# A change to a kernel

A Trainium2 kernel in raw Bass. Each change is traced through the code before it is run; then its result is given, and at the end why.

## The inputs

From the reference program:

~~~python
kernel_name = 'mk_adaln_ffn_d1_seqx_r8_3a8685'
~~~

The reference program's inputs, by name, type and shape:

~~~text
x: float32 [32, 32, 512]
itok_B_0_23: int32 [32]
L0_cond_W: float32 [512, 512]
L0_cond_b: float32 [512]
L0_cond_lora_As: float32 [32, 512, 16]
L0_cond_lora_Bs: float32 [32, 16, 512]
L0_ffn_router_w: float32 [512, 16]
L0_ffn_router_b: float32 [16]
L0_ffn_router_bias: float32 [16]
L0_ffn_ew1: float32 [16, 512, 128]
L0_ffn_eb1: float32 [16, 128]
L0_ffn_ew2: float32 [16, 512, 128]
L0_ffn_eb2: float32 [16, 128]
L0_ffn_ew3: float32 [16, 128, 512]
L0_ffn_eb3: float32 [16, 512]
L0_ffn_sw1: float32 [512, 256]
L0_ffn_sb1: float32 [256]
L0_ffn_sw2: float32 [512, 256]
L0_ffn_sb2: float32 [256]
L0_ffn_sw3: float32 [256, 512]
L0_ffn_sb3: float32 [512]
~~~

## The kernel

This version passes the check below. Parts that the changes do not touch are left out, as marked.

~~~python
from contextlib import ExitStack
import concourse.bass as bass
from concourse import mybir
# ... lines 4 to 9 stand in the diff
P = 128
SEQS, SEQ_LEN, DIM = 32, 32, 512
T = SEQS * SEQ_LEN
TILES = T // P
KC = DIM // P
SLOTS, RANK = 32, 16
LORA_SCALE = 32 / RANK
SEQ_PER_GROUP = P // RANK
GROUPS_L = SEQS * RANK // P
# ... lines 19 to 24 stand in the diff
W12 = KC * 2 * INTER
IC = SHARED // P
HALF = T // 2
XCHUNKS = GROUPS_L + 1
WARM_UP = 16
SHARED_OUT = TILES - 1
BIG = 3.0e38
UNROLL = 4
XT_RING = 4
EXPERTS_PER_LOAD = 4
ARENA_KIB = 180
LOOP_END = BLOCKS - BLOCKS % UNROLL
# ... lines 37 to 42 stand in the diff
    xt_rows = nc.dram_tensor("xt_rows", (T, DIM), F32, kind="Internal").ap()
    y_rows = nc.dram_tensor("y_rows", (K * T + BLOCKS * P, DIM), F32, kind="Internal").ap()
    with ExitStack() as ctx:
        def sb(name, shape, dt=F32):
            return ctx.enter_context(nc.sbuf_tensor(name, shape, dt))
        def sem(name):
            return ctx.enter_context(nc.semaphore(name))
        bank = [ctx.enter_context(nc.psum_tensor(f"bank{i}", [P, 512], F32)) for i in range(8)]
# ... lines 51 to 54 left out
        rb_sb = sb("rb_sb", [P, E])
        rbias_sb = sb("rbias_sb", [P, E])
        sb12_sb = sb("sb12_sb", [P, 2, IC])
# ... lines 58 to 66 left out
        yg_sb = at(0, "yg_sb", [P, TILES, K, DIM])
# ... lines 68 to 75 left out
        x_sb = at(112, "x_sb", [P, TILES, DIM])
# ... lines 77 to 83 left out
        sw3_raw = at(144, "sw3_raw", [P, IC, DIM])
        sw3_split = at(148, "sw3_h", [P, IC, DIM], F32R), at(144, "sw3_l", [P, IC, DIM], F32R)
# ... lines 86 to 89 left out
        onehot_off = at(152, "onehot_off", [P, K * TILES, P], F32R)
        hsT_sb = at(160, "hsT_sb", [P, IC, T])
        hsT_split = at(152, "hsT_h", [P, IC, T], F32R), at(160, "hsT_l", [P, IC, T], F32R)
        blk_tok = at(168, "blk_tok", [P, K * TILES, BPAD], F32R)
        blk_hit = at(172, "blk_hit", [P, K * TILES, BPAD])
        selpos = at(170, "selpos", [P, K, TILES, E])
        xg_sb = at(168, "xg_sb", [P, 4, DIM])
# ... lines 97 to 115 stand in the diff
        lora_row = sb("lora_row", [P, GROUPS_L], I32)
        lg = sb("lg", [P, TILES, E])
        lgs = sb("lgs", [P, TILES, E])
# ... lines 119 to 139 stand in the diff
        eid_f = sb("eid_f", [1, BPAD])
        top_f = sb("top_f", [1, 1])
        nused = sb("nused", [1, 1], I32)
        ngroups = sb("ngroups", [1, 1], I32)
        nused_even = sb("nused_even", [1, 1], I32)
        even16 = sb("even16", [1, 1])
# ... lines 146 to 157 stand in the diff
        slot_no = sb("slot_no", [P, BPAD])
        seq_in, small_in, x_in, b12_in, sw3_in = (
            sem("seq_in"), sem("small_in"), sem("x_in"), sem("b12_in"), sem("sw3_in"))
        condW_in = [sem(f"condW_in{k}") for k in range(KC)]
        xT_in = [sem(f"xT_in{c}") for c in range(XCHUNKS)]
        sw12_in, experts_in = sem("sw12_in"), sem("experts_in")
        lora_in = [sem(f"lora_in{g}") for g in range(GROUPS_L)]
        condW_hi, condW_done, rw_hi, rw_done = sem("condW_hi"), sem("condW_done"), sem("rw_hi"), sem("rw_done")
        xT_hi, xT_done, sw12_hi, sw12_done = sem("xT_hi"), sem("xT_done"), sem("sw12_hi"), sem("sw12_done")
        loraA_hi, loraA_done, loraB_hi, loraB_done = (
            sem("loraA_hi"), sem("loraA_done"), sem("loraB_hi"), sem("loraB_done"))
        lhT_hi, lhT_done, xtT_hi, xtT_done = sem("lhT_hi"), sem("lhT_done"), sem("xtT_hi"), sem("xtT_done")
        pool_step, consts_ready, consts_f = sem("pool_step"), sem("consts_ready"), sem("consts_f")
        lora_row_ready = sem("lora_row_ready")
        loraA_turned, lh_done, lh_masked = sem("loraA_turned"), sem("lh_done"), sem("lh_masked")
# ... lines 173 to 180 stand in the diff
            sem("left_ready"), sem("blk_hit_ready"), sem("blk_tok_ready"), sem("slot_row_ready"))
        slot_tok_ready, eid_ready, gate_ready, gateT_done, gateT_copied = (
            sem("slot_tok_ready"), sem("eid_ready"), sem("gate_ready"), sem("gateT_done"), sem("gateT_copied"))
        sh_gate_done, sh_up_done, sh_silu, sh_hidden = (
            sem("sh_gate_done"), sem("sh_up_done"), sem("sh_silu"), sem("sh_hidden"))
        gathered = [sem(f"gathered{s}") for s in range(4)]
        xg_turned, xgT_copied, a_done, pre_ready, act_ready, h_ready = (
            sem("xg_turned"), sem("xgT_copied"), sem("a_done"), sem("pre_ready"), sem("act_ready"), sem("h_ready"))
        h_turned, hT_copied, y_done, y_copied = sem("h_turned"), sem("hT_copied"), sem("y_done"), sem("y_copied")
        y_scattered = [sem(f"y_scattered{s}") for s in range(2)]
        shared_done, acc_shared, y_in = sem("shared_done"), sem("acc_shared"), [sem(f"y_in{i}") for i in range(TILES)]
        acc_done, out_stored = sem("acc_done"), sem("out_stored")
        def xt_place(i):
            return xt_ring[i % XT_RING // 2][:, i % 2, :]
# ... lines 195 to 201 stand in the diff
            return eng.value_load(eid[0:1, LOOP_AT:LOOP_AT + 1], min_val=FULL - UNROLL, max_val=LOOP_END - UNROLL)
        def blocks_left(eng):
            return eng.value_load(eid[0:1, LEFT_AT:LEFT_AT + 1], min_val=0, max_val=DRAINED)
        def each_group(eng, first, top, group):
# ... lines 206 to 221 left out
        def xT_chunk(c):
            return (0, slice(c * P, (c + 1) * P)) if c < 2 else (c - 1, slice(0, GT))
# ... lines 224 to 226 left out
        def _(sp):
# ... lines 228 to 242 left out
            sp.dma_start(rb_sb[:], router_b.partition_broadcast(P)).then_inc(small_in, 16)
            sp.dma_start(rbias_sb[:], router_bias.partition_broadcast(P)).then_inc(small_in, 16)
# ... lines 245 to 260 left out
            sp.wait_ge(sh_up_done, IC)
            sp.dma_start(b12_sb[:], b12.partition_broadcast(P)).then_inc(b12_in, 16)
            sp.wait_ge(sh_up_done, 2 * IC)
            for i in range(TILES):
                sp.wait_ge(y_copied, UNROLL + i)
                sp.dma_start(x_sb[:, i, :], x[i * P:(i + 1) * P, :]).then_inc(x_in, 16)
            sp.wait_ge(slot_row_ready, 1)
            even = sp.value_load(eid[0:1, EVEN_AT:EVEN_AT + 1], min_val=16 * FULL // 2, max_val=16 * (BLOCKS + 1) // 2)
            odd = sp.value_load(eid[0:1, ODD_AT:ODD_AT + 1], min_val=16 * FULL // 2, max_val=16 * BLOCKS // 2)
# ... lines 270 to 274 left out
            for i in range(TILES):
                sp.dma_start(yg_sb[:, i], y_rows[0:K * T, :].rearrange("(k i p) d -> i p k d", k=K, p=P)[i]
                             ).then_inc(y_in[i], 16)
            for n in range(TILES):
                i = out_order[n]
                sp.wait_ge(acc_done, n + 1)
                sp.dma_start(out[i * P:(i + 1) * P, :], x_sb[:, i, :]).then_inc(out_stored, 16)
            sp.wait_ge(out_stored, 16 * TILES)
        @block.gpsimd
        def _(pool):
            pool.iota(part_i[:], pattern=[[0, 1]], base=0, channel_multiplier=1).then_inc(consts_ready, 1)
            pool.iota(cols_i[:], pattern=[[1, P]], base=0, channel_multiplier=0).then_inc(consts_ready, 1)
            pool.iota(slot_no_i[:], pattern=[[P, BPAD]], base=0, channel_multiplier=1).then_inc(consts_ready, 1)
            pool.memset(ident[:], 0.0).then_inc(pool_step, 1)
# ... lines 289 to 302 stand in the diff
            def gather_lora(g):
                if g >= 2:
                    pool.wait_ge(loraA_turned, g - 1)
                    pool.wait_ge(loraB_done, g - 1)
                pool.indirect_dma_start(lora_raw[:, g % 2, :], None, lora,
                                        bass.IndirectOffsetOnAxis(ap=lora_row[:, g:g + 1], axis=0)).then_inc(lora_in[g], 16)
# ... lines 309 to 326 stand in the diff
                pool.wait_ge(xt_stored[s], 16 * TILES // XT_RING)
            def gather(b):
                if b >= 4:
                    pool.wait_ge(xg_turned, b - 3)
# ... lines 331 to 358 left out
            for i in range(SHARED_OUT):
                pool.wait_ge(scaled, K * (i + 1))
                pool.tensor_tensor(yg_sb[:, i, 0, :], yg_sb[:, i, 0, :], yg_sb[:, i, 1, :], ALU.add).then_inc(pair_added, 1)
        @block.scalar
        def _(act):
# ... lines 364 to 370 left out
            def hi_lora(g):
# ... lines 372 to 374 left out
                act.copy(loraA_split[0][:, g % 2], bank[5][:].rearrange("p (k r) -> p k r", k=KC)).then_inc(loraA_hi, 1)
# ... lines 376 to 381 left out
                    act.wait_ge(cond_done, 2 * g)
                act.copy(lhT_split[0][:], lhT_sb[:]).then_inc(lhT_hi, 1)
            def hi_xtT(i):
                act.wait_ge(xt_turned, i + 1)
# ... lines 386 to 391 stand in the diff
                hi_condW(k)
            hi_xT(1)
            hi_xT(2)
            hi_lora(0)
            hi_lhT(0)
            for i in range(TILES):
# ... lines 398 to 403 stand in the diff
                if i % 2 == 0 and g + 2 < XCHUNKS:
                    hi_xT(g + 2)
                if i == 1:
                    load_experts(act, 0, E // 2, w12_sb, w12)
                if i in (3, 4):
# ... lines 409 to 419 stand in the diff
                act.activation(sg_sb[:, u % 2, :], hidden_bank(u, 0)[:], ACT.Silu,
                               bias=sb12_sb[:, 0, u % IC:u % IC + 1]).then_inc(sh_silu, 1)
            def hi_hs(u):
# ... lines 423 to 428 stand in the diff
            for s in range(2):
# ... lines 430 to 437 stand in the diff
            def copy_xgT(b, s):
                act.wait_ge(xg_turned, b + 1)
                act.copy(xgT_sb[:, s % 2], bank[s % 2][:].rearrange("p (k t) -> p k t", k=KC)).then_inc(xgT_copied, 1)
# ... lines 441 to 443 left out
            def copy_hT(b, s):
                act.wait_ge(h_turned, b + 1)
                act.copy(hT_sb[:, s % 2, :], bank[4][:, 0:P]).then_inc(hT_copied, 1)
            def steps(b, s):
                copy_hT(b, s)
# ... lines 449 to 455 stand in the diff
            def group(b):
                for s in range(UNROLL):
                    steps(b + s, s)
# ... lines 459 to 464 left out
                        silu(top + (UNROLL + s + 1), s + 1)
            each_group(act, 0, top, group)
            drained(act, drain)
# ... lines 468 to 474 stand in the diff
            made = [0]
            def then(ins):
# ... lines 477 to 486 stand in the diff
            dve.wait_ge(seq_in, 16)
            then(dve.tensor_copy(slot_f[:], slot_i[:]))
            then(dve.tensor_scalar(slot_f2[:], slot_f[:], float(RANK), None, ALU.mult))
# ... lines 490 to 497 stand in the diff
            def lo_condW(k):
                dve.wait_ge(condW_hi, k + 1)
                rest(condW_split[1][:, k, :], condW_raw[:, k, :], condW_split[0][:, k, :], condW_done)
# ... lines 501 to 505 left out
            def lo_lora(g):
                dve.wait_ge(loraA_hi, g + 1)
                rest(loraA_split[1][:, g % 2], bank[5][:].rearrange("p (k r) -> p k r", k=KC),
# ... lines 509 to 511 left out
            def mask_lh(g):
                dve.wait_ge(lh_done, g + 1)
                dve.tensor_tensor(lhT_sb[:], bank[4][:, 0:GT], lmask[:].rearrange("p q r -> p (q r)"), ALU.mult
                                  ).then_inc(lh_masked, 1)
                dve.wait_ge(lhT_hi, g + 1)
                rest(lhT_split[1][:], lhT_sb[:], lhT_split[0][:], lhT_done)
            def lo_xtT(i):
                dve.wait_ge(xtT_hi, i + 1)
# ... lines 520 to 525 stand in the diff
                lo_condW(k)
            lo_xT(1)
            lo_xT(2)
            lo_lora(0)
            dve.wait_ge(consts_ready, 5)
# ... lines 531 to 534 left out
            rest(rw_split[:, :, 1, :], rw_raw[:], rw_split[:, :, 0, :], rw_done)
            for i in range(TILES):
                dve.wait_ge(cond_done, i + 1)
# ... lines 538 to 543 stand in the diff
                if i % 2 == 1 and g < GROUPS_L:
                    mask_lh(g)
                lo_xtT(i)
# ... lines 547 to 551 left out
            def hidden(u):
                dve.wait_ge(sh_up_done, u + 1)
                dve.wait_ge(sh_silu, u + 1)
                n, c = u // IC, u % IC
# ... lines 556 to 612 stand in the diff
            dve.tensor_tensor(blk_hit[:], blk_i[:].unsqueeze(2).to_broadcast([P, NJ, BPAD]),
                              cols_i[:, 0:BPAD].unsqueeze(1).to_broadcast([P, NJ, BPAD]), ALU.is_equal).then_inc(blk_hit_ready, 1)
            for j in range(0, NJ, NJ // 2):
# ... lines 616 to 634 stand in the diff
            then(dve.tensor_scalar(eid[0:1, LOOP_AT:LOOP_AT + 1], top_f[:], float(UNROLL), None, ALU.subtract))
            then(dve.tensor_scalar(eid[:, 0:BPAD], eid_f[:], float(E - 1), None, ALU.min))
            dve.wait_ge(left_ready, 1)
            dve.engine_nop().then_inc(eid_ready, 1)
            then(dve.tensor_scalar(slot_f32, slot_pair[:], float(K * T), None, ALU.add))
            then(dve.tensor_scalar(slot_empty, slot_pair[:], 0.0, None, ALU.is_equal))
            then(dve.tensor_tensor(slot_empty, slot_empty, slot_no[:], ALU.mult))
            then(dve.tensor_tensor(slot_row[:], slot_f32, slot_empty, ALU.add))
            then(dve.tensor_scalar(nused_even[:], nused[:], -2, None, ALU.bitwise_and))
# ... lines 644 to 651 stand in the diff
                dve.wait_ge(a_done, b + 1)
                dve.tensor_tensor(pre_sb[:, s % 2, :], bank[2 + s % 2][:, 0:2 * INTER],
                                  b12_sb[:, bass.ds(e * (2 * INTER), 2 * INTER)], ALU.add).then_inc(pre_ready, 1)
            def times_up(b, s):
                dve.wait_ge(act_ready, b + 1)
                dve.tensor_tensor(h_sb[:, s % 2, :], gl_sb[:, s % 2, :], pre_sb[:, s % 2, INTER:], ALU.mult).then_inc(h_ready, 1)
            def copy_y(b, s):
# ... lines 659 to 661 left out
                dve.tensor_copy(y_sb[:, s % 2, :], bank[5 + s % 2][:]).then_inc(y_copied, 1)
            add_bias(0, 0)
            times_up(0, 0)
            for b in range(UNROLL):
# ... lines 666 to 669 left out
                n, c = b // IC, b % IC
                unit = (slice(None), c, slice(n * HALF, (n + 1) * HALF))
                rest(hsT_split[1][unit], hsT_sb[unit], hsT_split[0][unit], hs_done)
                if b < IC:
# ... lines 674 to 690 left out
            def add_shared(i):
                dve.wait_ge(shared_done, i + 1)
                dve.tensor_tensor(x_sb[:, i, :], x_sb[:, i, :], shared_bank(i)[:], ALU.add).then_inc(acc_shared, 1)
            def add_experts(i):
                if i < SHARED_OUT:
                    dve.wait_ge(pair_added, i + 1)
                    dve.wait_ge(acc_shared, i + 1)
                    dve.tensor_tensor(x_sb[:, i, :], x_sb[:, i, :], yg_sb[:, i, 0, :], ALU.add).then_inc(acc_done, 1)
                    return
                dve.wait_ge(y_in[i], 16)
# ... lines 701 to 707 stand in the diff
                ins.then_inc(acc_done, 1)
            for i in range(TILES):
                add_shared(i)
# ... lines 711 to 722 left out
        def _(pe):
            def product(out, a, b, start, stop):
                for n, (p, q) in enumerate(((0, 0), (0, 1), (1, 0))):
                    mm = pe.matmul(out, a[p], b[q], start=(start and n == 0), stop=(stop and n == 2))
                return mm
# ... lines 728 to 739 left out
            def turn_lora(g):
                pe.wait_ge(lora_in[g], 16)
                for k in range(KC):
                    mm = pe.transpose(bank[5][:, k * P:(k + 1) * P], lora_raw[:, g % 2, k * P:(k + 1) * P], ident[:])
                mm.then_inc(loraA_turned, 1)
            def lora_h(g):
                pe.wait_ge(loraA_done, g + 1)
                pe.wait_ge(xT_done, g + 2)
                for k in range(KC):
                    mm = product(bank[4][:, 0:GT], [part[:, g % 2, k, :] for part in loraA_split],
                                 [part[:, k, :] for part in xT_split[g]],
                                 start=(k == 0), stop=(k == KC - 1))
                mm.then_inc(lh_done, 1)
# ... lines 753 to 759 left out
            def turn_xt(i):
                pe.wait_ge(xt_ready, i + 1)
                if i >= 2:
                    pe.wait_ge(xtT_done, i - 1)
                for k in range(KC):
                    mm = pe.transpose(bank[2 + i % 2][:, k * P:(k + 1) * P], xt_place(i)[:, k * P:(k + 1) * P], ident[:])
                mm.then_inc(xt_turned, 1)
            def logits(i):
                pe.wait_ge(xtT_done, i + 1)
                n, t = i * P // HALF, i * P % HALF
                hi, lo = xtT_split[n]
                for k in range(KC):
                    pe.matmul(bank[6][:, 2 * i * E:2 * (i + 1) * E], hi[:, k, t:t + P],
# ... lines 773 to 785 stand in the diff
                    if last == KC:
                        mm.then_inc((sh_gate_done, sh_up_done)[m], 1)
            pe.wait_ge(consts_ready, 4)
            for _ in range(WARM_UP):
                pe.transpose(bank[7][:, 0:P], ident[:], ident[:])
# ... lines 791 to 795 left out
            for i in range(TILES):
# ... lines 797 to 804 left out
                if i >= TILES - 2:
                    shared_up(0, (0,), (i - TILES + 2) * KC // 2, (i - TILES + 3) * KC // 2)
# ... lines 807 to 814 left out
                    pe.wait_ge(rw_done, 1)
                if i >= 1:
                    logits(i - 1)
# ... lines 818 to 837 stand in the diff
                    pe.wait_ge(onehots_ready, j // TILES + 1)
# ... lines 839 to 848 stand in the diff
                    mm.then_inc(gateT_done, 1)
            def turn_xg(b, s):
                pe.wait_ge(gathered[s % 4], ((b - s % 4) + 4) * 4)
                for k in range(KC):
                    mm = pe.transpose(bank[s % 2][:, k * P:(k + 1) * P], xg_sb[:, s % 4, k * P:(k + 1) * P], ident[:])
                mm.then_inc(xg_turned, 1)
            def expert_of(b):
                return pe.value_load(eid[0:1, bass.ds(b, 1)], min_val=0, max_val=E - 1)
            def up(b, s, e, first, last):
                if first == 0:
                    pe.wait_ge(xgT_copied, b + 1)
                for k in range(first, last):
                    mm = pe.matmul(bank[2 + s % 2][:, 0:2 * INTER], xgT_sb[:, s % 2, k, :],
                                   w12_sb[:, bass.ds(e * W12 + k * 2 * INTER, 2 * INTER)],
                                   start=(k == 0), stop=(k == KC - 1))
                if last == KC:
                    mm.then_inc(a_done, 1)
            def turn_h(b, s):
                pe.wait_ge(h_ready, b + 1)
                pe.transpose(bank[4][:, 0:P], h_sb[:, s % 2, :], ident[:]).then_inc(h_turned, 1)
            def down(b, s):
                e = expert_of(b)
# ... lines 871 to 873 left out
                pe.matmul(bank[5 + s % 2][:], hT_sb[:, s % 2, :], w3_sb[:, bass.ds(e * DIM, DIM)],
                          start=True, stop=True).then_inc(y_done, 1)
            def steps(b, s):
                e = expert_of(b + 1)
                up(b + 1, s + 1, e, 0, KC // 2)
                turn_h(b, s)
# ... lines 880 to 893 stand in the diff
            def group(b):
                for s in range(UNROLL):
                    steps(b + s, s)
            def drain(n):
                for s in range(n):
                    b = top + (UNROLL + s)
                    if s + 1 < n:
                        e = expert_of(b + 1)
                        up(b + 1, s + 1, e, 0, KC // 2)
                    turn_h(b, s)
                    if s + 2 < n:
                        turn_xg(b + 2, s + 2)
                    if s + 1 < n:
                        up(b + 1, s + 1, e, KC // 2, KC)
# ... lines 908 to 915 left out
            pe.wait_ge(sw3_done, IC)
            pe.wait_ge(hs_done, 2 * IC)
            for i in range(TILES):
                if i >= 4:
                    pe.wait_ge(acc_shared, i - 3)
                for c in range(IC):
# ... lines 922 to 925 left out
def kernel(x, itok_B_0_23, L0_cond_W, L0_cond_b, L0_cond_lora_As, L0_cond_lora_Bs, L0_ffn_router_w,
# ... lines 927 to 934 left out
    xf = np.asarray(x).reshape(T, DIM)
    w12 = np.concatenate([np.asarray(L0_ffn_ew1), np.asarray(L0_ffn_ew2)], axis=-1)
    w12 = w12.reshape(E, KC, P, 2 * INTER).transpose(0, 2, 1, 3).reshape(E, P, W12)
    laid = {
        "x": xf,
        "xT": xf.T.reshape(KC, P, T),
        "seq_slot": np.repeat(np.asarray(itok_B_0_23), RANK).reshape(GROUPS_L, P).T,
        "condWT": np.asarray(L0_cond_W).T.reshape(KC, P, DIM),
# ... lines 943 to 953 left out
        "sb12": np.stack([np.asarray(L0_ffn_sb1).reshape(IC, P).T, np.asarray(L0_ffn_sb2).reshape(IC, P).T], axis=1),
# ... lines 955 to 962 left out
    args.append(nc.dram_tensor("out_0", (T, DIM), F32, kind="ExternalOutput").ap())
# ... lines 964 to 966 left out
~~~

## The check

Each version is built for the chip and then run in the instruction-level simulator with its race detector on. The run must end, and the outputs must be finite and agree with the reference within bounds. A version can fail by a data race, a semaphore race, a deadlock, NaN or inf, wrong values, a read of memory that it has not written, or a refusal by the build. The simulator fills memory that was never written with NaN and refuses most reads of bytes that still belong to an earlier tile.

## Change 1, to the kernel above

~~~diff
--- before.py
+++ after.py
@@ -4,6 +4,8 @@
 F32 = mybir.dt.float32
 F32R = mybir.dt.float32r
 I32 = mybir.dt.int32
+U32 = mybir.dt.uint32
+BF16 = mybir.dt.bfloat16
 ALU = mybir.AluOpType
 ACT = mybir.ActivationFunctionType
 AX = mybir.AxisListType
@@ -19,6 +21,8 @@
 GT = T // GROUPS_L
 E, INTER, SHARED = 16, 128, 256
 GROUPS, PER_GROUP, LIM, K = 4, 4, 2, 2
+PAIRS = 4
+TOP = 8
 BLOCKS = (K * T + E * (P - 1)) // P
 FULL = K * T // P
 BPAD = 32
@@ -37,6 +41,7 @@
 DRAINED = BLOCKS - LOOP_END
 LOOP_AT, LEFT_AT, EVEN_AT, ODD_AT = range(BPAD, BPAD + 4)
 assert E // 2 == TILES == 2 * GROUPS_L
+assert K <= LIM and 2 * PAIRS == TILES and P == 1 << 7
 assert LOOP_END == 28 and DRAINED == UNROLL - 1 == 3 and FULL % UNROLL == 0
 def program(nc, x, xT, seq_slot, condWT, cond_b, lora, router_w, router_b, router_bias,
             w12, b12, w3, b3s, sw12, sb12, sw3, out):
@@ -97,19 +102,16 @@
         sg_sb = at(176, "sg_sb", [P, 2, HALF])
         ident = sb("ident", [P, P])
         ones = sb("ones", [P, P])
-        upper_r = sb("upper_r", [P, P], F32R)
-        ones_r = sb("ones_r", [P, P], F32R)
+        upper_b = sb("upper_b", [P, P], BF16)
+        ones_b = sb("ones_b", [P, P], BF16)
         lmask = sb("lmask", [P, SEQ_PER_GROUP, SEQ_LEN])
         tri16 = sb("tri16", [P, E, E])
-        tri4 = sb("tri4", [P, GROUPS, GROUPS])
         cols_i = sb("cols_i", [P, P], I32)
         cols = sb("cols", [P, P])
         part_i = sb("part_i", [P, 1], I32)
         part16_i = sb("part16_i", [P, 1], I32)
         part16 = sb("part16", [P, 1])
         slot_no_i = sb("slot_no_i", [P, BPAD], I32)
-        thr = sb("thr", [P, TILES])
-        desc = sb("desc", [P, E])
         slot_i = sb("slot_i", [P, GROUPS_L], I32)
         slot_f = sb("slot_f", [P, GROUPS_L])
         slot_f2 = sb("slot_f2", [P, GROUPS_L])
@@ -119,21 +121,18 @@
         ex = sb("ex", [P, TILES, E])
         sc = sb("sc", [P, TILES, E])
         sc1 = sb("sc1", [P, TILES, E])
+        best = sb("best", [P, TILES, TOP])
+        best_at = sb("best_at", [P, TILES, TOP], U32)
         tmp = sb("tmp", [P, TILES, E])
         red = sb("red", [P, TILES])
         red2 = sb("red2", [P, TILES])
-        gmax = sb("gmax", [P, TILES, GROUPS])
-        gcmp = sb("gcmp", [P, TILES, GROUPS, GROUPS])
-        geq = sb("geq", [P, TILES, GROUPS, GROUPS])
-        gpen = sb("gpen", [P, TILES, GROUPS])
         sel = sb("sel", [P, K, TILES, E])
-        val = sb("val", [P, K, TILES])
-        chosen = sb("chosen", [P, TILES, E], F32R)
+        chosen = sb("chosen", [P, TILES, E], BF16)
         gate = sb("gate", [P, TILES, E + 1])
         gateT = sb("gateT", [E + 1, T])
-        cnt = sb("cnt", [P, E])
+        padded_i = sb("padded_i", [P, E], I32)
+        padded = sb("padded", [P, E], I32)
         ncmp = sb("ncmp", [P, E, E])
-        nblk = sb("nblk", [P, E])
         base = sb("base", [P, E])
         ends = sb("ends", [P, E])
         ecmp = condb_sb[0:1, :].rearrange("p (b e) -> p b e", e=E)
@@ -146,12 +145,12 @@
         eid = sb("eid", [1, BPAD + 4], I32)
         rows_stored = sem("rows_stored")
         rank = lgs
-        pos = sb("pos", [P, K * TILES])
         pos_i = sb("pos_i", [P, K * TILES], I32)
         off_i = sb("off_i", [P, K * TILES], I32)
         blk_i = sb("blk_i", [P, K * TILES], I32)
         spent = ex[:].rearrange("p i e -> p (i e)")
-        slot_f32, slot_empty, pair_row = spent[:, 0:BPAD], spent[:, BPAD:2 * BPAD], spent[:, 2 * BPAD:2 * BPAD + K * TILES]
+        slot_f32, slot_empty = spent[:, 0:BPAD], spent[:, BPAD:2 * BPAD]
+        pair_row = sb("pair_row", [P, K * TILES])
         slot_pair = sb("slot_pair", [P, BPAD], I32)
         slot_tok = sb("slot_tok", [P, BPAD], I32)
         slot_row = sb("slot_row", [P, BPAD], I32)
@@ -173,8 +172,8 @@
         cond_done, xt_ready, xt_turned = sem("cond_done"), sem("xt_ready"), sem("xt_turned")
         xt_stored = [sem(f"xt_stored{s}") for s in range(XT_RING)]
         logits_done, shifted, exp_done, dve_step = sem("logits_done"), sem("shifted"), sem("exp_done"), sem("dve_step")
-        chosen_ready, ranks_done, onehots_ready, slots_done = (
-            sem("chosen_ready"), sem("ranks_done"), sem("onehots_ready"), sem("slots_done"))
+        chosen_ready, counts_done, ranks_done, onehots_ready, slots_done = (
+            sem("chosen_ready"), sem("counts_done"), sem("ranks_done"), sem("onehots_ready"), sem("slots_done"))
         hs_hi, hs_done, sw3_hi, sw3_done = sem("hs_hi"), sem("hs_done"), sem("sw3_hi"), sem("sw3_done")
         ahead_read, scaled, pair_added = sem("ahead_read"), sem("scaled"), sem("pair_added")
         left_ready, blk_hit_ready, blk_tok_ready, slot_row_ready = (
@@ -195,7 +194,7 @@
         def cond_bank(i):
             return bank[(0, 1, 7)[i % 3]]
         def hidden_bank(u, m):
-            return bank[((7, 0), (2, 3), (1, 5), (7, 0))[u][m]]
+            return bank[((7, 0), (2, 3), (1, 5), (7, 6))[u][m]]
         def shared_bank(i):
             return bank[(7, 0, 1, 2)[i % 4]]
         def last_group(eng):
@@ -289,14 +288,13 @@
             pool.memset(lmask[:], LORA_SCALE).then_inc(pool_step, 1)
             pool.memset(ones[:], 1.0).then_inc(pool_step, 1)
             pool.memset(tri16[:], 1.0).then_inc(pool_step, 1)
-            pool.memset(tri4[:], 1.0).then_inc(pool_step, 1)
-            pool.wait_ge(pool_step, 5)
+            pool.wait_ge(pool_step, 4)
             pool.affine_select(out=ident[:], in_=ident[:], compare_op=ALU.not_equal, fill=1.0, base=0,
                                pattern=[[-1, P]], channel_multiplier=1).then_inc(consts_ready, 1)
             pool.affine_select(out=lmask[:], in_=lmask[:], compare_op=ALU.is_ge, fill=0.0, base=0,
                                pattern=[[-RANK, SEQ_PER_GROUP], [0, SEQ_LEN]],
                                channel_multiplier=1).then_inc(pool_step, 1)
-            pool.wait_ge(pool_step, 6)
+            pool.wait_ge(pool_step, 5)
             pool.affine_select(out=lmask[:], in_=lmask[:], compare_op=ALU.is_ge, fill=0.0, base=RANK - 1,
                                pattern=[[RANK, SEQ_PER_GROUP], [0, SEQ_LEN]],
                                channel_multiplier=-1).then_inc(consts_ready, 1)
@@ -309,18 +307,16 @@
             pool.wait_ge(lora_row_ready, 1)
             gather_lora(0)
             gather_lora(1)
-            pool.affine_select(out=upper_r[:], in_=ones[:], compare_op=ALU.is_gt, fill=0.0, base=0,
+            pool.affine_select(out=upper_b[:], in_=ones[:], compare_op=ALU.is_gt, fill=0.0, base=0,
                                pattern=[[1, P]], channel_multiplier=-1).then_inc(consts_ready, 1)
-            pool.tensor_copy(ones_r[:], ones[:]).then_inc(consts_ready, 1)
+            pool.tensor_copy(ones_b[:], ones[:]).then_inc(consts_ready, 1)
             pool.affine_select(out=tri16[:], in_=tri16[:], compare_op=ALU.is_gt, fill=0.0, base=0,
                                pattern=[[1, E], [-1, E]], channel_multiplier=0).then_inc(consts_ready, 1)
-            pool.affine_select(out=tri4[:], in_=tri4[:], compare_op=ALU.is_gt, fill=0.0, base=0,
-                               pattern=[[1, GROUPS], [-1, GROUPS]], channel_multiplier=0).then_inc(consts_ready, 1)
             gather_lora(2)
             gather_lora(3)
             by_block = [P, K * TILES, BPAD]
             pool.wait_ge(blk_hit_ready, 1)
-            pool.tensor_tensor(blk_tok[:], blk_hit[:], pair_row.unsqueeze(2).to_broadcast(by_block), ALU.mult
+            pool.tensor_tensor(blk_tok[:], blk_hit[:], pair_row[:].unsqueeze(2).to_broadcast(by_block), ALU.mult
                                ).then_inc(blk_tok_ready, 1)
             pool.wait_ge(slot_tok_ready, 1)
             for s in range(XT_RING):
@@ -386,6 +382,10 @@
                 n, t = i * P // HALF, i * P % HALF
                 act.copy(xtT_split[n][0][:, :, t:t + P],
                          bank[2 + i % 2][:].rearrange("p (k t) -> p k t", k=KC)).then_inc(xtT_hi, 1)
+            def exps(q):
+                tiles = slice(2 * q, 2 * q + 2)
+                act.wait_ge(shifted, q + 1)
+                act.activation(ex[:, tiles], lgs[:, tiles], ACT.Exp).then_inc(exp_done, 1)
             hi_condW(0)
             hi_xT(0)
             for k in range(1, KC):
@@ -398,6 +398,8 @@
                 g = i // 2 + 1
                 if i % 2 == 0 and g < GROUPS_L:
                     hi_lora(g)
+                if i in (3, 5, 7):
+                    exps((i - 3) // 2)
                 if i % 2 == 1 and g < GROUPS_L:
                     hi_lhT(g)
                 hi_xtT(i)
@@ -409,11 +411,10 @@
                     if i == 3:
                         act.wait_ge(sw12_in, 16)
                     act.copy(sw12_split[0][:, i - 3], sw12_raw[:, i - 3]).then_inc(sw12_hi, 1)
-            act.wait_ge(shifted, 1)
-            act.activation(ex[:], lgs[:], ACT.Exp).then_inc(exp_done, 1)
+            exps(PAIRS - 1)
             for s in range(2, XT_RING):
                 act.wait_ge(xt_stored[s], 16 * TILES // XT_RING)
-            for u in range(2 * IC):
+            def gate_silu(u):
                 act.wait_ge(sh_gate_done, u + 1)
                 if u >= 2:
                     act.wait_ge(sh_hidden, u - 1)
@@ -423,6 +424,8 @@
                 act.wait_ge(sh_hidden, u + 1)
                 n, c = u // IC, u % IC
                 act.copy(hsT_split[0][:, c, n * HALF:(n + 1) * HALF], hsT_sb[:, c, n * HALF:(n + 1) * HALF]).then_inc(hs_hi, 1)
+            for u in range(3):
+                gate_silu(u)
             act.wait_ge(slots_done, 1)
             hi_hs(0)
             hi_hs(1)
@@ -430,8 +433,7 @@
                 act.wait_ge(xt_stored[s], 16 * TILES // XT_RING)
             act.wait_ge(sw3_in, 16)
             act.copy(sw3_split[0][:], sw3_raw[:]).then_inc(sw3_hi, 1)
-            hi_hs(2)
-            hi_hs(3)
+            gate_silu(3)
             for n in range(2):
                 act.wait_ge(gateT_done, n + 1)
                 act.copy(gateT[:, n * 512:(n + 1) * 512], bank[(4, 2)[n]][0:E + 1, :]).then_inc(gateT_copied, 1)
@@ -449,7 +451,9 @@
                 copy_xgT(b + 2, s + 2)
                 silu(b + 1, s + 1)
             copy_xgT(0, 0)
+            hi_hs(2)
             copy_xgT(1, 1)
+            hi_hs(3)
             silu(0, 0)
             act.wait_ge(eid_ready, 1)
             top = last_group(act)
@@ -468,7 +472,7 @@
             for i in range(SHARED_OUT):
                 act.wait_ge(y_in[i], 16)
                 for k in range(K):
-                    act.activation(yg_sb[:, i, k, :], yg_sb[:, i, k, :], ACT.Copy, scale=val[:, k, i:i + 1]
+                    act.activation(yg_sb[:, i, k, :], yg_sb[:, i, k, :], ACT.Copy, scale=best[:, i, k:k + 1]
                                    ).then_inc(scaled, 1)
         @block.vector
         def _(dve):
@@ -477,10 +481,10 @@
                 made[0] += 1
                 ins.then_inc(dve_step, 1)
                 dve.wait_ge(dve_step, made[0])
-            def over_tiles(ap):
-                return ap.unsqueeze(1).to_broadcast([P, TILES, E])
-            def over_experts(ap):
-                return ap.unsqueeze(2).to_broadcast([P, TILES, E])
+            def over_tiles(ap, n=TILES):
+                return ap.unsqueeze(1).to_broadcast([P, n, E])
+            def over_experts(ap, n=TILES):
+                return ap.unsqueeze(2).to_broadcast([P, n, E])
             dve.wait_ge(consts_ready, 3)
             then(dve.tensor_scalar(part16_i[:], part_i[:], RANK - 1, None, ALU.bitwise_and))
             then(dve.tensor_copy(part16[:], part16_i[:]))
@@ -490,8 +494,7 @@
             dve.tensor_scalar(lora_row[:], slot_f2[:], part16[:, 0:1], None, ALU.add).then_inc(lora_row_ready, 1)
             then(dve.tensor_copy(cols[:], cols_i[:]))
             then(dve.tensor_copy(slot_no[:], slot_no_i[:]))
-            then(dve.tensor_scalar(thr[:], cols[:, 0:TILES], float(P), None, ALU.mult))
-            then(dve.tensor_scalar(desc[:], cols[:, 0:E], -1.0, float(E), ALU.mult, ALU.add))
+            then(dve.tensor_scalar(pair_row[:], slot_no[:, 0:K * TILES], float(-K * T), None, ALU.add))
             dve.memset(gate[:, :, E:E + 1], 1.0).then_inc(consts_f, 1)
             def rest(lo, whole, hi, made_sem):
                 dve.tensor_tensor(lo, whole, hi.bitcast(F32), ALU.subtract).then_inc(made_sem, 1)
@@ -520,6 +523,33 @@
                 n, t = i * P // HALF, i * P % HALF
                 rest(xtT_split[n][1][:, :, t:t + P], bank[2 + i % 2][:].rearrange("p (k t) -> p k t", k=KC),
                      xtT_split[n][0][:, :, t:t + P], xtT_done)
+            logit_parts = bank[6][:, 0:TILES * 2 * E].rearrange("p (i m e) -> p i m e", m=2, e=E)
+            def shift_logits(q):
+                tiles = slice(2 * q, 2 * q + 2)
+                dve.wait_ge(logits_done, q + 1)
+                then(dve.tensor_tensor(lg[:, tiles], logit_parts[:, tiles, 0, :], over_tiles(rb_sb[:], 2), ALU.add))
+                then(dve.tensor_tensor(lg[:, tiles], logit_parts[:, tiles, 1, :], lg[:, tiles], ALU.add))
+                then(dve.tensor_reduce(red[:, tiles], lg[:, tiles], AX.X, ALU.max))
+                dve.tensor_tensor(lgs[:, tiles], lg[:, tiles], over_experts(red[:, tiles], 2), ALU.subtract).then_inc(shifted, 1)
+            def choose(q):
+                tiles = slice(2 * q, 2 * q + 2)
+                dve.wait_ge(exp_done, q + 1)
+                then(dve.tensor_reduce(red[:, tiles], ex[:, tiles], AX.X, ALU.add))
+                then(dve.reciprocal(red2[:, tiles], red[:, tiles]))
+                then(dve.tensor_tensor(tmp[:, tiles], ex[:, tiles], over_experts(red2[:, tiles], 2), ALU.mult))
+                then(dve.tensor_tensor(sc[:, tiles], tmp[:, tiles], over_tiles(rbias_sb[:], 2), ALU.add))
+                for i in range(2 * q, 2 * q + 2):
+                    made[0] += 1
+                    dve.max(best[:, i], sc[:, i]).then_inc(dve_step, 1)
+                dve.wait_ge(dve_step, made[0])
+                for i in range(2 * q, 2 * q + 2):
+                    made[0] += 1
+                    dve.max_index(best_at[:, i], best[:, i], sc[:, i]).then_inc(dve_step, 1)
+                dve.wait_ge(dve_step, made[0])
+                by_pick = [P, K, 2, E]
+                then(dve.tensor_tensor(sel[:, :, tiles], best_at[:, tiles, 0:K].rearrange("p i k -> p k i").unsqueeze(3).to_broadcast(by_pick),
+                                       cols_i[:, 0:E].unsqueeze(1).unsqueeze(1).to_broadcast(by_pick), ALU.is_equal))
+                dve.tensor_tensor(chosen[:, tiles], sel[:, 0, tiles], sel[:, 1, tiles], ALU.add).then_inc(chosen_ready, 1)
             lo_condW(0)
             lo_xT(0)
             for k in range(1, KC):
@@ -538,6 +568,10 @@
                 if i >= XT_RING:
                     dve.wait_ge(xt_stored[i % XT_RING], 16 * (i // XT_RING))
                 dve.tensor_tensor(xt_place(i), cond_bank(i)[:], condb_sb[:], ALU.add).then_inc(xt_ready, 1)
+                if i in (3, 5, 7):
+                    shift_logits((i - 3) // 2)
+                if i in (4, 6):
+                    choose((i - 4) // 2)
                 g = i // 2 + 1
                 if i % 2 == 0 and g < GROUPS_L:
                     lo_lora(g)
@@ -556,57 +590,21 @@
                 dve.scalar_tensor_tensor(out=hsT_sb[:, c, n * HALF:(n + 1) * HALF], in0=hidden_bank(u, 1)[:],
                                          scalar=sb12_sb[:, 1, c:c + 1], in1=sg_sb[:, u % 2, :],
                                          op0=ALU.add, op1=ALU.mult).then_inc(sh_hidden, 1)
-            dve.wait_ge(consts_ready, 9)
-            dve.wait_ge(logits_done, 1)
-            parts = bank[6][:, 0:TILES * 2 * E].rearrange("p (i m e) -> p i m e", m=2, e=E)
-            then(dve.tensor_tensor(lg[:], parts[:, :, 0, :], over_tiles(rb_sb[:]), ALU.add))
-            then(dve.tensor_tensor(lg[:], parts[:, :, 1, :], lg[:], ALU.add))
-            then(dve.tensor_reduce(red[:], lg[:], AX.X, ALU.max))
-            dve.tensor_tensor(lgs[:], lg[:], over_experts(red[:]), ALU.subtract).then_inc(shifted, 1)
-            dve.wait_ge(exp_done, 1)
-            then(dve.tensor_reduce(red[:], ex[:], AX.X, ALU.add))
-            then(dve.reciprocal(red2[:], red[:]))
-            then(dve.tensor_tensor(tmp[:], ex[:], over_experts(red2[:]), ALU.mult))
-            then(dve.tensor_tensor(sc[:], tmp[:], over_tiles(rbias_sb[:]), ALU.add))
-            then(dve.tensor_reduce(gmax[:], sc[:].rearrange("p i (g m) -> p i g m", m=PER_GROUP), AX.X, ALU.max))
-            pair = [P, TILES, GROUPS, GROUPS]
-            mine, other = gmax[:].unsqueeze(3).to_broadcast(pair), gmax[:].unsqueeze(2).to_broadcast(pair)
-            then(dve.tensor_tensor(gcmp[:], other, mine, ALU.is_gt))
-            then(dve.tensor_tensor(geq[:], other, mine, ALU.is_equal))
-            then(dve.tensor_tensor(geq[:], geq[:], tri4[:].unsqueeze(1).to_broadcast(pair), ALU.mult))
-            then(dve.tensor_tensor(gcmp[:], gcmp[:], geq[:], ALU.add))
-            then(dve.tensor_reduce(gpen[:], gcmp[:], AX.X, ALU.add))
-            then(dve.tensor_scalar(gpen[:], gpen[:], float(LIM), -BIG, ALU.is_ge, ALU.mult))
-            then(dve.tensor_tensor(sc1[:].rearrange("p i (g m) -> p i g m", m=PER_GROUP),
-                                   sc[:].rearrange("p i (g m) -> p i g m", m=PER_GROUP),
-                                   gpen[:].unsqueeze(3).to_broadcast([P, TILES, GROUPS, PER_GROUP]), ALU.add))
-            for k in range(K):
-                then(dve.tensor_reduce(val[:, k, :], sc1[:], AX.X, ALU.max))
-                then(dve.tensor_tensor(tmp[:], sc1[:], over_experts(val[:, k, :]), ALU.is_equal))
-                then(dve.tensor_tensor(tmp[:], tmp[:], over_tiles(desc[:]), ALU.mult))
-                then(dve.tensor_reduce(red[:], tmp[:], AX.X, ALU.max))
-                then(dve.tensor_tensor(sel[:, k], over_tiles(desc[:]), over_experts(red[:]), ALU.is_equal))
-                if k == 0:
-                    then(dve.scalar_tensor_tensor(out=sc1[:], in0=sel[:, 0], scalar=-BIG, in1=sc1[:],
-                                                  op0=ALU.mult, op1=ALU.add))
-            dve.tensor_tensor(chosen[:], sel[:, 0], sel[:, 1], ALU.add).then_inc(chosen_ready, 1)
-            then(dve.tensor_scalar(pair_row, slot_no[:, 0:K * TILES], float(-K * T), None, ALU.add))
+            choose(PAIRS - 2)
+            shift_logits(PAIRS - 1)
+            choose(PAIRS - 1)
             hidden(0)
-            hidden(1)
+            dve.wait_ge(counts_done, 1)
+            then(dve.tensor_scalar(padded_i[:], bank[6][:, TILES * 2 * E:TILES * 2 * E + E], float(P - 1), None, ALU.add))
+            then(dve.tensor_scalar(padded[:], padded_i[:], -P, None, ALU.bitwise_and))
+            dve.wait_ge(consts_ready, 8)
+            then(dve.tensor_tensor(ncmp[:], padded[:].unsqueeze(1).to_broadcast([P, E, E]), tri16[:], ALU.mult))
+            then(dve.tensor_reduce(base[:], ncmp[:], AX.X, ALU.add))
             dve.wait_ge(ranks_done, 1)
-            then(dve.tensor_reduce(cnt[:], bank[4][:, P:2 * P].rearrange("p (i e) -> p e i", e=E), AX.X, ALU.add))
-            cmp8 = [P, E, TILES]
-            then(dve.tensor_tensor(ncmp[:, :, 0:TILES], cnt[:].unsqueeze(2).to_broadcast(cmp8),
-                                   thr[:].unsqueeze(1).to_broadcast(cmp8), ALU.is_gt))
-            then(dve.tensor_reduce(nblk[:], ncmp[:, :, 0:TILES], AX.X, ALU.add))
-            then(dve.tensor_tensor(ncmp[:], nblk[:].unsqueeze(1).to_broadcast([P, E, E]), tri16[:], ALU.mult))
-            then(dve.tensor_reduce(base[:], ncmp[:], AX.X, ALU.add))
-            then(dve.scalar_tensor_tensor(out=rank[:], in0=over_tiles(base[:]), scalar=float(P),
-                                          in1=bank[4][:, 0:P].rearrange("p (i e) -> p i e", e=E),
-                                          op0=ALU.mult, op1=ALU.add))
+            then(dve.tensor_tensor(rank[:], bank[4][:, 0:P].rearrange("p (i e) -> p i e", e=E), over_tiles(base[:]), ALU.add))
             then(dve.tensor_tensor(selpos[:], sel[:], rank[:].unsqueeze(1).to_broadcast([P, K, TILES, E]), ALU.mult))
-            then(dve.tensor_reduce(pos[:], selpos[:].rearrange("p k i e -> p (k i) e"), AX.X, ALU.add))
-            then(dve.tensor_copy(pos_i[:], pos[:]))
+            with nc.allow_low_precision(reason="positions are whole numbers below 2 ** 13"):
+                then(dve.tensor_reduce(pos_i[:], selpos[:].rearrange("p k i e -> p (k i) e"), AX.X, ALU.add))
             then(dve.tensor_scalar(blk_i[:], pos_i[:], P.bit_length() - 1, None, ALU.arith_shift_right))
             then(dve.tensor_scalar(off_i[:], pos_i[:], P - 1, None, ALU.bitwise_and))
             NJ = K * TILES
@@ -616,19 +614,19 @@
                 by_offset = [P, NJ // 2, P]
                 dve.tensor_tensor(onehot_off[:, j:j + NJ // 2], off_i[:, j:j + NJ // 2].unsqueeze(2).to_broadcast(by_offset),
                                   cols_i[:].unsqueeze(1).to_broadcast(by_offset), ALU.is_equal).then_inc(onehots_ready, 1)
-            then(dve.tensor_tensor(tmp[:], sel[:, 0], over_experts(val[:, 0, :]), ALU.mult))
-            then(dve.tensor_tensor(sc1[:], sel[:, 1], over_experts(val[:, 1, :]), ALU.mult))
+            then(dve.tensor_tensor(tmp[:], sel[:, 0], over_experts(best[:, :, 0]), ALU.mult))
+            then(dve.tensor_tensor(sc1[:], sel[:, 1], over_experts(best[:, :, 1]), ALU.mult))
             dve.tensor_tensor(gate[:, :, 0:E], tmp[:], sc1[:], ALU.add).then_inc(gate_ready, 1)
+            hidden(1)
             dve.wait_ge(slots_done, 1)
             then(dve.tensor_copy(slot_pair[:], bank[6][:, 0:BPAD]))
             dve.tensor_scalar(slot_tok[:], slot_pair[:], T - 1, None, ALU.bitwise_and).then_inc(slot_tok_ready, 1)
             hidden(2)
-            hidden(3)
-            then(dve.tensor_tensor(ends[:], base[:], nblk[:], ALU.add))
+            then(dve.tensor_tensor(ends[:], base[:], padded[:], ALU.add))
             then(dve.tensor_tensor(ecmp, ends[0:1, :].unsqueeze(1).to_broadcast([1, BPAD, E]),
-                                   cols[0:1, 0:BPAD].unsqueeze(2).to_broadcast([1, BPAD, E]), ALU.is_le))
+                                   slot_no[0:1, 0:BPAD].unsqueeze(2).to_broadcast([1, BPAD, E]), ALU.is_le))
             then(dve.tensor_reduce(eid_f[:], ecmp, AX.X, ALU.add))
-            then(dve.tensor_copy(nused[:], ends[0:1, E - 1:E]))
+            then(dve.tensor_scalar(nused[:], ends[0:1, E - 1:E], 1.0 / P, None, ALU.mult))
             dve.tensor_scalar(eid[0:1, LEFT_AT:LEFT_AT + 1], nused[:], DRAINED, None, ALU.bitwise_and).then_inc(left_ready, 1)
             then(dve.tensor_scalar(ngroups[:], nused[:], LOOP_END, None, ALU.bitwise_and))
             then(dve.tensor_copy(top_f[:], ngroups[:]))
@@ -644,8 +642,9 @@
             then(dve.tensor_copy(even16[:], nused_even[:]))
             then(dve.tensor_scalar(even16[:], even16[:], 8.0, None, ALU.mult))
             then(dve.tensor_copy(eid[0:1, ODD_AT:ODD_AT + 1], even16[:]))
-            dve.scalar_tensor_tensor(out=eid[0:1, EVEN_AT:EVEN_AT + 1], in0=ends[0:1, E - 1:E], scalar=16.0,
+            dve.scalar_tensor_tensor(out=eid[0:1, EVEN_AT:EVEN_AT + 1], in0=ends[0:1, E - 1:E], scalar=16.0 / P,
                                      in1=even16[:], op0=ALU.mult, op1=ALU.subtract).then_inc(slot_row_ready, 1)
+            hidden(3)
             dve.wait_ge(b12_in, 16)
             def add_bias(b, s):
                 e = dve.value_load(eid[0:1, bass.ds(b, 1)], min_val=0, max_val=E - 1)
@@ -701,7 +700,7 @@
                 dve.wait_ge(acc_shared, i + 1)
                 for k in range(K):
                     ins = dve.scalar_tensor_tensor(out=x_sb[:, i, :], in0=yg_sb[:, i, k, :],
-                                                   scalar=val[:, k, i:i + 1], in1=x_sb[:, i, :],
+                                                   scalar=best[:, i, k:k + 1], in1=x_sb[:, i, :],
                                                    op0=ALU.mult, op1=ALU.add)
                     if k < K - 1:
                         then(ins)
@@ -773,13 +772,15 @@
                               rw_split[:, k].rearrange("p m e -> p (m e)"), start=(k == 0), stop=False)
                     mm = pe.matmul(bank[6][:, 2 * i * E:(2 * i + 1) * E], lo[:, k, t:t + P],
                                    rw_split[:, k, 0, :], start=False, stop=(k == KC - 1))
-                if i == TILES - 1:
+                if i % 2 == 1:
                     mm.then_inc(logits_done, 1)
             def shared_up(u, parts=(0, 1), first=0, last=KC):
                 n, c = u // IC, u % IC
                 if u == 3 and first == 0 and parts[0] == 0:
                     pe.wait_ge(sh_hidden, 1)
                 for m in parts:
+                    if u == 3 and m == 1:
+                        pe.wait_ge(slot_tok_ready, 1)
                     for k in range(first, last):
                         mm = product(hidden_bank(u, m)[:], [part[:, m, k, c * P:(c + 1) * P] for part in sw12_split],
                                      [part[:, k, :] for part in xtT_split[n]], start=(k == 0), stop=(k == KC - 1))
@@ -818,20 +819,22 @@
             shared_up(0, (1,), 0, KC // 2)
             logits(TILES - 1)
             shared_up(0, (1,), KC // 2, KC)
-            shared_up(1)
-            shared_up(2, (0,))
-            pe.wait_ge(chosen_ready, 1)
-            pe.wait_ge(consts_ready, 9)
-            flat = chosen[:].rearrange("p i e -> p (i e)")
-            pe.matmul(bank[4][:, 0:P], upper_r[:], flat, start=True, stop=False)
+            shared_up(1, (0,))
+            pe.wait_ge(chosen_ready, PAIRS)
+            pe.wait_ge(consts_ready, 8)
+            counts = bank[6][:, TILES * 2 * E:TILES * 2 * E + E]
+            for i in range(TILES):
+                mm = pe.matmul(counts, ones_b[:], chosen[:, i, :], start=(i == 0), stop=(i == TILES - 1))
+            mm.then_inc(counts_done, 1)
+            pe.matmul(bank[4][:, 0:P], upper_b[:], chosen[:].rearrange("p i e -> p (i e)"), start=True, stop=False)
             for i in range(TILES - 1):
                 n = TILES - 1 - i
-                pe.matmul(bank[4][:, (i + 1) * E:P], ones_r[:], chosen[:, i, :].unsqueeze(1).to_broadcast([P, n, E]),
-                          start=False, stop=(i == TILES - 2))
-            pe.matmul(bank[4][:, P:2 * P], ones_r[:], flat, start=True, stop=True).then_inc(ranks_done, 1)
-            shared_up(2, (1,))
-            shared_up(3, (0,))
-            shared_up(3, (1,), 0, KC // 2)
+                mm = pe.matmul(bank[4][:, (i + 1) * E:P], ones_b[:], chosen[:, i, :].unsqueeze(1).to_broadcast([P, n, E]),
+                               start=False, stop=(i == TILES - 2))
+            mm.then_inc(ranks_done, 1)
+            shared_up(1, (1,))
+            shared_up(2, (0,))
+            shared_up(2, (1,), 0, KC // 2)
             pe.wait_ge(blk_tok_ready, 1)
             for j in range(K * TILES):
                 if j % TILES == 0:
@@ -839,10 +842,11 @@
                 mm = pe.matmul(bank[6][:, 0:BPAD], onehot_off[:, j, :], blk_tok[:, j, :],
                                start=(j == 0), stop=(j == K * TILES - 1))
             mm.then_inc(slots_done, 1)
-            shared_up(3, (1,), KC // 2, KC)
+            shared_up(2, (1,), KC // 2, KC)
+            shared_up(3)
             pe.wait_ge(consts_f, 1)
             pe.wait_ge(gate_ready, 1)
-            pe.wait_ge(sh_hidden, 2)
+            pe.wait_ge(sh_silu, 2)
             for i in range(TILES):
                 mm = pe.transpose(bank[(4, 2)[i // 4]][0:E + 1, (i % 4) * P:(i % 4 + 1) * P], gate[:, i, :], ident[:])
                 if i % 4 == 3:
@@ -880,14 +884,18 @@
                 turn_xg(b + 2, s + 2)
                 up(b + 1, s + 1, e, KC // 2, KC)
                 down(b, s)
-            pe.wait_ge(sh_hidden, 4)
+            pe.wait_ge(sh_silu, 3)
             pe.wait_ge(slot_tok_ready, 1)
             pe.wait_ge(gateT_copied, 2)
             turn_xg(0, 0)
-            turn_xg(1, 1)
             pe.wait_ge(eid_ready, 1)
             pe.wait_ge(experts_in, 16 * ((E + E // 2) // EXPERTS_PER_LOAD + E // 2 // 2))
-            up(0, 0, expert_of(0), 0, KC)
+            pe.wait_ge(sh_hidden, 2)
+            e0 = expert_of(0)
+            up(0, 0, e0, 0, KC // 2)
+            turn_xg(1, 1)
+            up(0, 0, e0, KC // 2, KC)
+            pe.wait_ge(sh_hidden, 4)
             for b in range(UNROLL):
                 steps(b, b)
             top = last_group(pe)
~~~

### Trace

**1. The diff, in order.**
- Constants: `U32`, `BF16`, `PAIRS = 4`, `TOP = 8`.
- Buffers: `upper_b`, `ones_b`, `chosen` become bf16. `tri4`, `thr`, `desc`, `val`, `cnt`, `nblk`, `pos` and the group buffers go. `best`, `best_at`, `padded_i`, `padded` are new. `pair_row` gets its own tensor. `counts_done` is new.
- `hidden_bank(3)` moves from banks (7, 0) to (7, 6).
- Pool: one `pool_step` and one `consts_ready` increment fewer.
- ACT: `exps(q)` per pair; `gate_silu(3)`, `hi_hs(2)`, `hi_hs(3)` move later; the scale comes from `best`.
- DVE: `shift_logits(q)` and `choose(q)` enter the tile loop; counts are read from bank 6; `hidden(1)` and `hidden(3)` move later.
- PE: `logits_done` per pair; a counts matmul into bank 6 columns 256:272; `shared_up` reordered; waits before the gate transposes and expert prologue changed.

**2. Pool counts.** Four memsets give `pool_step` 4, and the first `lmask` select gives 5. `consts_ready`: three iotas, `ident`, `lmask`, `upper_b`, `ones_b`, `tri16` make 8, matching both `wait_ge(consts_ready, 8)`.

**3. Selection.** With K = 2 and LIM = 2, the two best experts lie in the two best groups, so a global top two agrees apart from ties. Positions: `padded = (cnt + 127) & -128`, `base` its exclusive prefix sum, `rank = prefix + base`, and `nused = ends/128` is exact. `slot_no` on partition 0 is 128·b, consistent with `ends` now counted in slots. `pair_row` is written before use. The arithmetic holds.

**4. Deadlock in the tile loop?** DVE trip 3 waits `logits_done >= 1`, which comes from `logits(1)`. PE issues that in trip 2 and it needs `xtT_done >= 2`, from DVE trip 1. ACT trip 3 waits `shifted >= 1`, given in DVE trip 3 before `mask_lh`. DVE trip 4 waits `exp_done >= 1` from ACT trip 3. Trips 5 and 7 repeat the pattern. After the loop `shift_logits(3)` needs `logits(7)`, which needs `lo_xtT(7)`, already issued. The printed lines show no cycle.

**5. Bank 6 inside the loop.** Before the change, `logits_done` fired once, after `logits(7)`, and DVE read bank 6 only then. Now `shift_logits(q)` reads bank 6 while later `logits(i)` still write it. Does anything order the read against those writes?
- `shift_logits(0)`, DVE trip 3, reads columns 0:64 in its first two instructions, after `logits_done >= 1`.
- `logits(2)`, PE trip 3, writes columns 64:96 of the same bank on all 128 partitions. Its own wait is `pe.wait_ge(xtT_done, 3)`, from `lo_xtT(2)` in DVE trip 2, before the read.
- The other chain is `turn_xt`, which waits `xt_ready >= i + 1`. In DVE trip 3, `xt_place(3)` is written with `.then_inc(xt_ready, 1)` one line above `shift_logits(0)`, so `xt_ready = 4` says nothing about the read.
- If PE trip 3 runs `turn_xt(3)` and then `logits(2)`, PE is released by `xt_ready = 4`: it does four transposes and later writes bank 6, while DVE goes on to read bank 6.
- If PE trip i ran `turn_xt(i - 1)`, the order would be weaker still. If it ran `turn_xt(i + 1)` before the logits, `xt_ready = 5` would close trip 3.
- Lines 797 to 814, which place `turn_xt`, `lora_h` and the cond matmuls, are left out.
- `logits(3)` waits `xtT_done >= 4`, from `lo_xtT(3)` after the read; that one is ordered.
- Trip 5: `shift_logits(1)` reads 64:128 while `logits(4)` writes 128:160 behind `xtT_done >= 5` (DVE trip 4). Trip 7: the read of 128:192 faces `logits(6)` at 192:224 behind `xtT_done >= 7` (DVE trip 6).

The Trainium skill, page "PSUM — Partial Sum Buffer", states that a TensorE write and a VectorE read of one bank and quadrant collide even at disjoint columns. The diff adds no wait for PE on `shifted`, and no printed line orders three such pairs.

**6. Written-bits in bank 6.** `start=(k == 0)` clears bits, not data, so finished logits stay readable. The counts group starts after `chosen_ready >= 4`, when all logit reads are over. DVE reads the counts after `counts_done`. The slots matmul follows `blk_tok_ready`, which descends from those reads. `shared_up(3)` part 1 waits `slot_tok_ready`, incremented after the `slot_pair` copy. These accesses are ordered.

**7. Bank 2 under the gate transposes.** The wait falls from `sh_hidden >= 2` to `sh_silu >= 2`. Of what `shared_up(1)` wrote, bank 2 is read by `gate_silu(1)` only, and bank 3 by `hidden(1)`, so `sh_silu >= 2` suffices. Bank 4 ranks were read before `gate_ready`. Closed.

**8. Expert prologue.**
- `turn_xg(0)` writes bank 0, last read by `hidden(0)`; `sh_hidden >= 1` was waited in `shared_up(3)`.
- `turn_xg(1)` writes bank 1, read by `gate_silu(2)`; `sh_silu >= 3` covers it.
- `up(0)` writes bank 2 after `gateT_copied >= 2`.
- `steps(0)` touches banks 3, 4, 0 and 5 after `sh_hidden >= 4`.
- `gate_silu(3)` needs `sh_hidden >= 2` and `sh_gate_done >= 4`. PE gives the latter before part 1's wait on `slot_tok_ready`.
- `hidden(1)` needs `sh_up_done >= 2`, given before PE waits `blk_tok_ready`.

No cycle forms here.

**9. Arena aliasing.** `hsT_h` at 152 KiB overlays `onehot_off`; `hi_hs(0)` stays behind `slots_done`. `hsT_sb` at 160 to 168 KiB and `sg_sb` at 176 KiB keep their writers. What else lies at 160 KiB, apart from `hsT_l`, is in lines left out. `lgs` is reused as `rank` only after `exp_done >= 4`. `spent` aliases `ex` and is written after the last `choose`.

**10. Operands.** Each DVE instruction takes at most one PSUM input. Both matmul operands are bf16, with 0/1 values summed in fp32. The `is_equal` compares U32 with I32 and the `padded` product mixes I32 with fp32; on such mixes and on `max_index` operands the Trainium skill does not say. The int32 reduce carries `allow_low_precision`. `rb_sb` is now read from DVE trip 3; the `small_in` wait is in lines left out. A refusal remains possible but is not shown.

**11. Weighing.** The one fault that follows from the printed lines is the bank 6 conflict of step 5, first met as `shift_logits(0)` against `logits(2)`. It is met before any later access. An unseen wait in the PE loop could close it, and a build refusal from step 10 would precede it but rests on unknown behaviour. The forecast is a PSUM bank race, with a pass as the main alternative.

Verdict before the run: it fails with a data race (chance of passing: 42 in 100).

### Result

The version failed with a data race.

~~~text
PsumBankConflict: PSUM bank conflict (core 0): PE WRITE(bank6) and the earlier DVE READ(bank6) both use PSUM bank 6, partitions 0-31, and nothing orders them: the earlier instruction is DVE instruction #39 and engine PE is only synchronized with DVE instructions through #37.
Prior Instruction I-1028 : DVE TensorTensor wait:S[dve_step]>=8 out=[dt.float32@lg_set:[[128, 128], [1, 32]]] in=[dt.float32@bank6_set+16:[[512, 128], [32, 2], [1, 16]], dt.float32@lg_set:[[128, 128], [1, 32]]] op=AluOpType.add  update:S[dve_step]++1
Current Instruction I-2039 :  PE Matmult wait:S[xtT_done]>=3 out=[dt.float32@bank6_set+64:[[512, 128], [1, 32]]] in=[dt.float32r@rw_split_set:[[128, 128], [1, 32]], dt.float32r@xtT_h0_65_set+256:[[2048, 128], [1, 128]]] start_tensor_calc=True stop_tensor_calc=False tile_size=(128, 128) tile_position=(0, 0) 
~~~

## Trying a fix

Step 5 found it: DVE #39, I-1028, the second bank 6 read of `shift_logits(0)`, against PE I-2039 at column 64, the first write of `logits(2)`, released by `xtT_done >= 3`. `logits(2)`, `logits(4)` and `logits(6)` each need a wait on `shifted`, which follows both reads.

~~~diff
--- before.py
+++ after.py
@@ -766,4 +766,6 @@
             def logits(i):
                 pe.wait_ge(xtT_done, i + 1)
+                if i >= 2 and i % 2 == 0:
+                    pe.wait_ge(shifted, i // 2)
                 n, t = i * P // HALF, i * P % HALF
                 hi, lo = xtT_split[n]
~~~

`shifted` reaches 1, 2, 3 after the reads that face `logits(2)`, `logits(4)`, `logits(6)`; odd tiles stay ordered by `xtT_done`. The risk is a cycle: DVE needs `cond_done >= i + 1` before `shift_logits`. `logits(i - 1)` is the last line of PE's trip, so tile i's products likely precede it. `logits_done` comes from the previous trip. Later faults in the new selection or reordered banks could have been hidden, yet steps 6 to 9 found none, so a pass is likelier. Chance of passing: 73 in 100.

The patched version passed the check.

The pass confirms that the three waits on `shifted` order the reads before the even `logits` and form no cycle; the patched version was not run on a chip. The patch cures the fault, and the whole change stays. It gives up the overlap of `logits(2)`, `logits(4)` and `logits(6)` with the reads of the pair before. The forecast's order of tile i's products before `logits(i - 1)` was a guess at left-out lines, marked likely.

## Why change 1 failed

The rule stands in the Trainium skill, page "PSUM — Partial Sum Buffer": two engines on one bank and quadrant collide even at disjoint columns, and colliding reads mostly return wrong data. The simulator's message applies the same rule, and on a chip the two accesses could collide too if they met in time. The passing kernel had these reads as well, but `logits_done` fired only at `i == TILES - 1`, after the last logits write.

The trace in hindsight. Step 5 decided it, and it holds. No other step was needed for the fault.

Step 5 rested on the left-out PE loop lines; the message settles that nothing there orders the pair, and the number through which PE is synchronized likely fits its reading of `xt_ready`. The pairs in trips 5 and 7 were not reported, but the patch covers them. Steps 9 and 10 also rested in part on left-out lines. The kernel was built, so step 10's refusal doubts are settled, and the patched version's simulator pass raised no fault over the arena or `small_in`. The trace named no second fault.

To carry over. When the reads of a PSUM bank move into the loop that is still filling it, check for every later matmul into that bank and quadrant, at any columns, that its own wait or an earlier wait of PE descends from a semaphore increment made by the read or by a later compute instruction or drain of the reading engine.
